# A change to a kernel

A Trainium2 kernel in raw Bass. Each change is traced through the code before it is run; then its result is given, and at the end why.

## The inputs

From the reference program:

~~~python
kernel_name = 'mk_gnn_resnorm_d1_gnn_r8_3713f8'
_drawn_inputs = setup_inputs
def setup_inputs(seed: int=0):
    np.random.seed(seed)
    _w = jnp.asarray
    def _rec_inputs():
        import jax
        import jax.numpy as jnp
        _gk = jax.random.key(seed)
        x = -0.000202 + 1 * jax.random.normal(jax.random.fold_in(_gk, 1), (6250, 128), jnp.float32)
        src = jax.random.randint(jax.random.fold_in(_gk, 2), (200000,), 0, 6250, jnp.int32)
        dst = jnp.minimum((6250 * jax.random.uniform(jax.random.fold_in(_gk, 3), (200000,)) ** 2.0).astype(jnp.int32), 49999)
        _o = jnp.argsort(dst, stable=True)
        src = src[_o]
        dst = dst[_o]
        edge_attr_64 = -7.08334e-05 + 0.999895 * jax.random.normal(jax.random.fold_in(_gk, 11), (200000, 64), jnp.float32)
        return (x, src, dst, edge_attr_64)
    x, src, dst, edge_attr_64 = _rec_inputs()
    def _L0_gnn_setup():
        import jax, jax.numpy as jnp
        import numpy as np
        N = 6250
        E = 75000
        HID = 128
        EDIM = 64
        BN_EPS = 1e-05
        key = jax.random.key(seed)
        ks = jax.random.split(key, 10)
        s = 1.0 / np.sqrt(HID)
        se = 1.0 / np.sqrt(EDIM)
        return {'x': jax.random.normal(ks[0], (N, HID), jnp.float32), 'edge_attr': jax.random.normal(ks[1], (E, EDIM), jnp.float32), 'We': jax.random.uniform(ks[2], (EDIM, HID), jnp.float32, -se, se), 'be': jnp.zeros((HID,), jnp.float32), 'W1': jax.random.uniform(ks[3], (HID, HID), jnp.float32, -s, s), 'b1': jnp.zeros((HID,), jnp.float32), 'W2': jax.random.uniform(ks[4], (HID, HID), jnp.float32, -s, s), 'b2': jnp.zeros((HID,), jnp.float32), 'gamma': jnp.ones((HID,), jnp.float32), 'beta': jnp.zeros((HID,), jnp.float32), 'eps': jnp.zeros((), jnp.float32), 'edge_index': jax.random.randint(ks[5], (2, E), 0, N, jnp.int32)}
    _L0_gnn_all = _L0_gnn_setup()
    _L0_gnn_in = {k: v for k, v in _L0_gnn_all.items() if k in ('We', 'be', 'W1', 'b1', 'W2', 'b2', 'gamma', 'beta', 'eps')}
    del _L0_gnn_all
    return {'x': x, 'src': src, 'dst': dst, 'edge_attr_64': edge_attr_64, 'L0_gnn_We': _L0_gnn_in['We'], 'L0_gnn_be': _L0_gnn_in['be'], 'L0_gnn_W1': _L0_gnn_in['W1'], 'L0_gnn_b1': _L0_gnn_in['b1'], 'L0_gnn_W2': _L0_gnn_in['W2'], 'L0_gnn_b2': _L0_gnn_in['b2'], 'L0_gnn_gamma': _L0_gnn_in['gamma'], 'L0_gnn_beta': _L0_gnn_in['beta'], 'L0_gnn_eps': _L0_gnn_in['eps']}
def setup_inputs(seed=0):
    import zlib
    import numpy as np
    out = dict(_drawn_inputs(seed))
    spreads = {'L0_gnn_be': (0.0, 0.1),
     'L0_gnn_b1': (0.0, 2.0),
     'L0_gnn_b2': (0.0, 2.0),
     'L0_gnn_gamma': (1.0, 0.2),
     'L0_gnn_beta': (0.0, 0.1)}
    factors = {}
    for name, (base, spread) in spreads.items():
        noise = np.random.default_rng([zlib.crc32(name.encode()), seed]).standard_normal(out[name].shape)
        drawn = base * np.exp(spread * noise) if base else spread * noise
        out[name] = jnp.asarray(drawn.astype(out[name].dtype))
    for name, factor in factors.items():
        out[name] = (out[name] * factor).astype(out[name].dtype)
    return out
~~~

## The kernel

This version passes the check below. Parts that the changes do not touch are left out, as marked.

~~~python
import concourse.bass as bass
from concourse import mybir
from contextlib import ExitStack
def gine_layer_kernel(
    nc: bass.Bass,
    x: bass.AP,
    xt: bass.AP,
    src_loop: bass.AP,
    src_row: bass.AP,
    src_col: bass.AP,
    dst_tiles: bass.AP,
    dst_last: bass.AP,
    eat: bass.AP,
    we: bass.AP,
    be: bass.AP,
    w1: bass.AP,
    b1: bass.AP,
    w2: bass.AP,
    b2: bass.AP,
    gamma: bass.AP,
    beta: bass.AP,
    eps: bass.AP,
    out: bass.AP,
):
# ... lines 25 to 28 left out
    ALU = mybir.AluOpType
    ACT = mybir.ActivationFunctionType
    AX = mybir.AxisListType
    P = 128
    N, HID = x.shape
    EDIM, E = eat.shape
    K = EDIM + 1
    EPS = 1e-5
    GROUP = 4
    WIN = 64
    SPAN = src_loop.shape[2] // GROUP
    PARTS = 2
    SLOTS = SPAN * PARTS
    TILES = SPAN * GROUP
    ITERS = src_loop.shape[0] // PARTS
    FULL = E // P
    REST = E - FULL * P
    GE = GROUP * P
    LOOPED = ITERS * SLOTS
    LASTT = FULL - LOOPED * GROUP
    GROUPS = LOOPED + 1
    LASTG = LOOPED
    assert 0 <= LASTT < GROUP and REST > 0
    NBLK = -(-N // P)
    BANKW = 512
    GBLK = -(-GROUPS // P)
    START = 1
    PIECE = -(-NBLK // 4)
    PIECES = [(b, min(PIECE, NBLK - b)) for b in range(0, NBLK, PIECE)]
    NQ = len(PIECES)
    SORTED = (3, 6, 9)
    STEPS = (((0, 1), ()), ((2, 3), ()), ((4, 5), ()), ((6, 7), ()), ((8, 9), ()), ((10, 11), ()),
             ((12, 13), ()), ((14, 15), ()), ((16, 17), ()), ((18, 19), (20,)))
    NS = len(SORTED)
    HALF = 2
    EDGES = HALF * P
    CAP = 32
    NPAIR = -(-NBLK // 2)
    PAIRS = 4
    NTILE = -(-NPAIR // PAIRS)
    ROTATE = 2
    LEAD = 2
    NSTEP = NS * NTILE
    FIRST = tuple(q for k in range(NS) for q in range(SLOTS) if k * NTILE in STEPS[q][0])
    GAP = tuple((FIRST[k] - FIRST[k - 1]) % SLOTS for k in range(NS))
    LOWT = 3
    LOWP = LOWT * PAIRS
    assert len(FIRST) == NS and (NPAIR - LOWP) * CAP <= 416
    FAR = 8192.0
    AHEAD = 1
    CH = 484
    EARLY = 12
    EARLY_N = EARLY * CH
    TAIL = (N - EARLY_N) // 4 * 2
    CHUNKS = [(c * CH, CH) for c in range(EARLY)] + [(EARLY_N, TAIL), (EARLY_N + TAIL, N - EARLY_N - TAIL)]
    BATCHES = [(0, 4), (4, 8), (12, 8), (20, 8), (28, 8), (36, 8), (44, 5)]
    BY_ACT = 4
    assert BATCHES[-1][0] + BATCHES[-1][1] == NBLK and N < FAR and EDGES <= 2 * P
    BANK = BANKW
    WALL = -(-N // BANK)
    SPLIT = [(0, 7), (7, WALL)]
    ctx = ExitStack()
    with ctx:
        def sb(name, shape, dt=fp32):
            return ctx.enter_context(nc.sbuf_tensor(name, shape, dt))
        def sem(name):
            return ctx.enter_context(nc.semaphore(name))
        accT = sb("accT", [HID, N + WIN])
        xT = sb("xT", [HID, N])
        ea = [sb(f"ea{h}", [K, TILES * P]) for h in range(PARTS)]
        xg = sb("xg", [P, SLOTS, GROUP, HID])
        msg = sb("msg", [P, 2, GROUP, HID])
        hot = sb("hot", [P, 2, GROUP, WIN])
        idxb = [sb(f"idxb{h}", [P, TILES], i32) for h in range(PARTS)]
        idx_last = sb("idx_last", [P, GROUP], i32)
        rel = sb("rel", [P, FULL + 1])
        base = sb("base", [P, GROUPS])
        basei = sb("basei", [P, GROUPS], i32)
        over = sb("over", [P, 2])
        overT = sb("overT", [1, 1])
        flag = sb("flag", [1, 2], i32)
        flagf = sb("flagf", [1, 4])
        iota_i = sb("iota_i", [P, P], i32)
        ident = sb("ident", [P, P])
        epsc = sb("epsc", [P, 2])
        ones = sb("ones", [P, P])
        wea = sb("wea", [K, HID])
        w1s = sb("w1s", [HID, HID])
        w2s = sb("w2s", [HID, HID])
        par = sb("par", [HID, 5])
# ... lines 119 to 160 left out
        SETS = [(halves, 4096), (halves, 4096 + SEL1 + SEL2), (spare, 4800)][0:NS]
# ... lines 162 to 168 left out
        g_xg = sb("g_xg", [P, HID])
        g_msg = sb("g_msg", [P, HID])
        g_dst = sb("g_dst", [P, 4])
        g_far = sb("g_far", [P, 2])
        ps = ctx.enter_context(nc.psum_tensor("ps", [P, 8, BANK], fp32))
        iota = ps[:, 6, 0:WIN]
        nodes = ps[:, 6, WIN:WIN + NBLK]
        cum = ps[:, 4, 416:416 + HALF * NPAIR].rearrange("p (t b) -> p t b", t=HALF)
        low_at = ps[0:NPAIR, 4, 468:468 + CAP]
        slot_at = ps[:, 4, 0:EDGES]
        found = ps[:, 5, 0:EDGES].rearrange("p (t n) -> p t n", t=HALF)
        def low_of_pairs(a, b):
            return ps[:, 4, 0:(b - a) * CAP]
        def ps_lin(k):
            return ps[:, k, :].rearrange("p (t n) -> p t n", t=GROUP)
        def ps_win():
            return ps[:, 2, 0:WIN]
        def ps_rows(p):
            return ps[:, (3, 7)[p % ROTATE], 0:3 * HID]
        s_xrow = sem("s_xrow")
        s_part = [sem("s_hi"), sem("s_mid")]
        s_rest = [sem("s_rest"), sem("s_least")]
        s_src = sem("s_src")
        s_own = sem("s_own")
        s_oh = sem("s_oh")
        s_cum = sem("s_cum")
# ... lines 195 to 209 left out
        s_small = sem("s_small")
# ... lines 211 to 213 left out
        s_idx = [sem(f"s_idx{h}") for h in range(PARTS)]
        s_xg = [sem(f"s_xg{g}") for g in range(SLOTS)]
        s_last = sem("s_last")
        s_pro = sem("s_pro")
        s_tr = sem("s_tr")
        s_we = sem("s_we")
        s_x2 = sem("s_x2")
        s_init = sem("s_init")
        s_lin = sem("s_lin")
        s_pre = sem("s_pre")
        s_msg = sem("s_msg")
        s_hot = sem("s_hot")
        s_win = sem("s_win")
        s_acc = sem("s_acc")
        s_flag = sem("s_flag")
        g_const = sem("g_const")
        g_load = sem("g_load")
        g_gat = sem("g_gat")
        g_lin = sem("g_lin")
        g_vec = sem("g_vec")
        g_sum = sem("g_sum")
        s_m1 = [sem("s_m1"), sem("r_m1")]
        s_h1 = [sem("s_h1"), sem("r_h1")]
        s_m2 = [sem("s_m2"), sem("r_m2")]
# ... lines 238 to 253 left out
        def wait_apart(eng, semaphore, value):
            eng.wait_ge(semaphore, value)
            eng.sem_inc(s_apart, 1)
        LAST = [(j, P) for j in range(LASTT)] + [(LASTT, REST)]
        LAST_E0 = LASTG * GE
        def spans(i):
            return not isinstance(i, int) or START <= i < ITERS - AHEAD
        def special(i, g):
            return g in SORTED and spans(i)
        def batch(j, k):
            return (j - START) * NS + k
        def at_step(j, p):
            return (j - START) * NSTEP + p
        def frame(i, g, x):
            q = g + LEAD + x
            return (i, q) if q < SLOTS else (i + 1, q - SLOTS)
        def starting(i, g, x):
            j, q = frame(i, g, x)
            return [(j, k) for k in range(NS) if FIRST[k] == q and spans(j)]
        def steps(i, g, x, part):
            j, q = frame(i, g, x)
            return [(j, p) for p in STEPS[q][part] if spans(j)]
        def gathered(i, g):
            if special(i, g):
                return i * (16 * (GROUP - HALF)) + 16 * (GROUP - HALF + HALF * START)
            if g in SORTED and i >= START:
                return (i + 1) * (16 * GROUP) - 16 * HALF * (ITERS - AHEAD - START)
            return (i + 1) * (16 * GROUP)
        def before(i, g):
            if isinstance(i, int):
                return gathered(i - 1, g)
            if special(i, g):
                return i * (16 * (GROUP - HALF)) + 16 * HALF * START
            return i * (16 * GROUP)
        def run(eng, iteration):
            for i in range(START + 1):
                iteration(i)
            with eng.Fori(START + 1, ITERS - AHEAD - 1) as i:
                iteration(i)
            for i in range(ITERS - AHEAD - 1, ITERS):
                iteration(i)
        def flags_at(i, g):
            return isinstance(i, int) and i == ITERS - 1 and g == 5
        def flags(eng):
            eng.wait_ge(s_flag, 2)
            return (eng.value_load(flag[0:1, 0:1], min_val=0, max_val=1),
                    eng.value_load(flag[0:1, 1:2], min_val=0, max_val=1))
        def early(i, g):
            if not isinstance(i, int) or i < ITERS - AHEAD:
                return []
            at = (i - (ITERS - AHEAD)) * SLOTS + g
            return [c for c in range(EARLY) if c * (AHEAD * SLOTS) // EARLY == at]
        LATE = (ITERS - AHEAD) * SLOTS - 2
        def bank1(c):
            return 4 if c < EARLY else 4 + c % 2
        def bank2(c):
            return 5 if c < EARLY else 6 + c % 2
        def shared(n):
            return (0, 0, 4, 0, 4, 4, 1)[n]
        def zt(b, rows):
            return ps[0:rows, b // 4 % 8, b % 4 * P:(b % 4 + 1) * P]
        @block.sync
        def _(sp):
            def load_idx(i, h):
                sp.dma_start(idxb[h][:, :], src_loop[PARTS * i + h]).then_inc(s_idx[h], 16)
            def load_ea(i, h):
                sp.dma_start(ea[h][0:EDIM, :], eat[:, bass.ds((PARTS * i + h) * (TILES * P), TILES * P)])\
                  .then_inc(s_ea[h], 16)
# ... lines 322 to 332 left out
            def iteration(i):
                if isinstance(i, int) and i == 0:
                    return
                for h in range(PARTS):
                    for g in range(h * SPAN, (h + 1) * SPAN):
                        wait_apart(sp, s_xg[g], before(i, g))
                    load_idx(i, h)
                    wait_apart(sp, s_lin, (i - 1) * SLOTS + (h + 1) * SPAN)
                    load_ea(i, h)
            run(sp, iteration)
            sp.wait_ge(s_lin, (ITERS - 1) * SLOTS + SPAN)
            sp.dma_start(ea[0][0:EDIM, 0:E - LAST_E0], eat[:, LAST_E0:E]).then_inc(s_ea[0], 16)
            sp.wait_ge(s_flag, 1)
            general = sp.value_load(flag[0:1, 0:1], min_val=0, max_val=1)
            with sp.If(general > 0):
                def tile(t, r, n):
                    wait_apart(sp, g_sum, n * len(SPLIT))
                    sp.dma_start(g_idx[0:r, :], src_col[bass.ds(t * P, r), :]).then_inc(g_load, 16)
                    sp.dma_start(g_ea[0:EDIM, 0:r], eat[:, bass.ds(t * P, r)]).then_inc(g_load, 16)
# ... lines 352 to 356 left out
            for n, (b0, nb) in enumerate(BATCHES):
# ... lines 358 to 361 left out
                if whole < nb:
                    rows = N - (b0 + whole) * P
                    sp.dma_start(out[(b0 + whole) * P:N, :], y[0:rows, b0 + whole, :]).then_inc(s_out, 16)
            sp.wait_ge(s_out, 16 * (len(BATCHES) + (N % P > 0)))
        @block.gpsimd
        def _(pool):
            pool.memset(ident[:, :], 0.0).then_inc(s_const, 1)
            pool.iota(iota_i[:, :], pattern=[[1, P]], base=0, channel_multiplier=0).then_inc(s_const, 1)
            pool.iota(node[:, :], pattern=[[P, NBLK]], base=0, channel_multiplier=1).then_inc(s_const, 1)
# ... lines 371 to 373 left out
            def gather(slot, j, rows, index, done):
                pool.indirect_dma_start(
                    out=xg[0:rows, slot, j, :], out_offset=None, in_=x,
                    in_offset=bass.IndirectOffsetOnAxis(ap=index, axis=0)).then_inc(done, 16)
            def iteration(i):
                for g in range(SLOTS):
                    h, at = divmod(g * GROUP, TILES)
                    if at == 0:
                        wait_apart(pool, s_idx[h], (i + 1) * 16)
                    if not isinstance(i, int) or i:
                        wait_apart(pool, s_pre, (i - 1) * SLOTS + g + 1)
                    for j in range(GROUP - HALF * special(i, g)):
                        gather(g, j, P, idxb[h][:, at + j:at + j + 1], s_xg[g])
            run(pool, iteration)
            pool.wait_ge(s_last, 16 * len(LAST))
            pool.wait_ge(s_pre, (ITERS - 1) * SLOTS + 1)
            for j, r in LAST:
                gather(0, j, r, idx_last[0:r, j:j + 1], s_xg[0])
            pool.wait_ge(s_flag, 1)
            general = pool.value_load(flag[0:1, 0:1], min_val=0, max_val=1)
            with pool.If(general > 0):
                pool.wait_ge(s_h2[0], EARLY)
                pool.iota(iota_all[:, 0:N].bitcast(i32), pattern=[[1, N]], base=0, channel_multiplier=0)\
                    .then_inc(g_const, 1)
                def tile(r, n):
                    wait_apart(pool, g_load, (n + 1) * 32)
                    pool.indirect_dma_start(
                        out=g_xg[0:r, :], out_offset=None, in_=x,
                        in_offset=bass.IndirectOffsetOnAxis(ap=g_idx[0:r, :], axis=0)).then_inc(g_gat, 16)
# ... lines 403 to 414 left out
        def _(act):
# ... lines 416 to 421 left out
            for j, v in enumerate((b1, b2, gamma, beta)):
                act.dma_start(par[:, j:j + 1], v).then_inc(s_small, 16)
            act.dma_start(w1s[:, :], w1).then_inc(s_small, 16)
            act.dma_start(w2s[:, :], w2).then_inc(s_small, 16)
            whole = N // P
            act.wait_ge(s_pro, 2)
# ... lines 428 to 431 left out
            act.wait_ge(s_pro, 3)
            act.activation(accT[:, 0:N], xT[:, :], ACT.Copy, scale=eps_plus1).then_inc(s_init, 1)
            act.activation(xT[:, :], xT[:, :], ACT.Copy, scale=2.0).then_inc(s_x2, 1)
            def hidden(c, z):
                act.wait_ge(s_m1[z], c + 1)
                if c >= 2:
                    act.wait_ge(s_m2[z], c - 1)
                w = CHUNKS[c][1]
                act.activation(h1[:, c % 2, 0:w], ps[:, bank1(c), 0:w], ACT.Relu, bias=b1s).then_inc(s_h1[z], 1)
            def second(c, z):
                act.wait_ge(s_m2[z], c + 1)
                c0, w = CHUNKS[c]
                act.activation(h2[:, c0:c0 + w], ps[:, bank2(c), 0:w], ACT.Identity, bias=b2s)\
                   .then_inc(s_h2[z], 1)
            def part(q, which):
                if which:
                    act.wait_ge(s_rest[0], q + 1)
                else:
                    act.wait_ge(s_xrow, 32)
                a, b = PIECES[q][0], sum(PIECES[q])
                act.activation(x3[:, a:b, which, :], xrow[:, a:b, :], ACT.Copy).then_inc(s_part[which], 1)
            def keep_slots(j, k):
                b = batch(j, k)
                act.wait_ge(s_slot, b + 1)
                if not isinstance(b, int) or b:
                    act.wait_ge(s_sel2, 2 * b)
                act.activation(slotS[:, :], slot_at, ACT.Copy).then_inc(s_slotS, 1)
            def keep_rows(j, p):
                t, n = p % NTILE, at_step(j, p)
                act.wait_ge(s_st1, n + 1)
                if not isinstance(n, int) or n >= NTILE:
                    act.wait_ge(s_join, n - NTILE + 1)
                r = min(P, (NPAIR - t * PAIRS) * CAP)
                act.activation(rows3[0:r, t, :, :].rearrange("p a h -> p (a h)"), ps_rows(p)[0:r, :], ACT.Copy)\
                   .then_inc(s_rows, 1)
            def take(j, p):
                act.wait_ge(s_join, at_step(j, p) + 1)
                act.activation(xg[:, SORTED[p // NTILE], GROUP - HALF:GROUP, :], found, ACT.Copy).then_inc(s_took, 1)
            def keep(i, g):
                for part in range(2):
                    for j, p in steps(i, g, 0, part):
                        keep_rows(j, p)
                for part in range(2):
                    for j, p in steps(i, g, -1, part):
                        if p % NTILE == NTILE - 1:
                            take(j, p)
            held = []
            def iteration(i):
                for g in range(SLOTS):
                    n = i * SLOTS + g
                    k = g % 2
                    keep(i, g)
                    act.wait_ge(s_pre, n + 1)
                    act.activation(msg[:, k, :, :], msg[:, k, :, :], ACT.Relu).then_inc(s_msg, 1)
                    if isinstance(i, int) and i == START - 1 and g < 2 * NQ:
                        part(g // 2, g % 2)
                    for j, b in starting(i, g, 3):
                        keep_slots(j, b)
                    for c in early(i, g):
                        if c == 0:
                            act.wait_ge(s_small, 16 * 6)
                        hidden(c, 0)
                        if c:
                            second(c - 1, 0)
                    if flags_at(i, g):
                        held.extend(flags(act))
            run(act, iteration)
            general, redo = held
            second(EARLY - 1, 0)
            act.wait_ge(s_pre, LASTG + 1)
            k = LASTG % 2
            act.activation(msg[:, k, 0:LASTT, :], msg[:, k, 0:LASTT, :], ACT.Relu).then_inc(s_msg, 1)
            act.activation(msg[0:REST, k, LASTT, :], msg[0:REST, k, LASTT, :], ACT.Relu).then_inc(s_msg, 1)
            with act.If(redo > 0):
                act.wait_ge(s_st, EARLY)
                for c in range(EARLY):
                    hidden(c, 1)
                    second(c, 1)
            for c in range(EARLY, len(CHUNKS)):
                hidden(c, 0)
                if c > EARLY:
                    second(c - 1, 0)
            second(len(CHUNKS) - 1, 0)
            act.wait_ge(s_bn, 1)
            act.activation(bn_sd, bn_var, ACT.Sqrt, bias=epsc[:, 0:1]).then_inc(s_sd, 1)
            act.wait_ge(s_bn, 2)
            def normed(n):
                b0, nb = BATCHES[n]
                a, b = b0 * P, min(N, (b0 + nb) * P)
                act.activation(accT[:, a:b], h2[:, a:b], ACT.Relu, scale=bn_scale, bias=bn_shift)\
                   .then_inc(s_relu[0], 1)
            def deviation(n):
                b0, nb = BATCHES[n]
                act.wait_ge(s_var, n + 1)
                act.activation(ln[:, DEV, b0:b0 + nb], ln[:, VAR, b0:b0 + nb], ACT.Sqrt, bias=epsc[:, 0:1],
                               scale=1.0 / HID).then_inc(s_lsd, 1)
            normed(0)
            normed(1)
# ... lines 530 to 543 left out
        def _(dve):
            done = [0]
            def step(ins):
                done[0] += 1
                ins.then_inc(s_pro, 1)
                dve.wait_ge(s_pro, done[0])
# ... lines 550 to 554 left out
            step(dve.tensor_scalar_add(eps_plus1, eps1, 1.0))
            dve.memset(accT[:, N:N + WIN], 0.0).then_inc(s_init, 1)
            dve.memset(ones[:, :], 1.0)
            dve.memset(lnst[:, NBLK - 1, :], 0.0)
# ... lines 559 to 591 left out
            def excess():
                step(dve.tensor_reduce(over[:, 0:1], rel[:, 0:FULL], AX.X, ALU.max))
                step(dve.tensor_tensor(over[0:REST, 0:1], over[0:REST, 0:1], rel[0:REST, FULL:FULL + 1], ALU.max))
                dve.nop().then_inc(s_tr, 1)
            def settle():
                dve.wait_ge(s_tr, 7)
                step(dve.tensor_reduce(overT[0:1, 0:1], ps[0:1, 7, 0:P], AX.X, ALU.max))
                step(dve.tensor_scalar(flagf[0:1, 0:1], overT[0:1, 0:1], float(WIN), None, ALU.is_ge))
                dve.tensor_copy(flag[0:1, 0:1], flagf[0:1, 0:1]).then_inc(s_flag, 1)
                step(dve.tensor_reduce(flagf[0:1, 1:2], base[0:1, LATE:GROUPS], AX.X, ALU.min))
                step(dve.tensor_scalar(flagf[0:1, 2:3], flagf[0:1, 1:2], float(EARLY_N), None, ALU.is_lt))
                step(dve.tensor_tensor(flagf[0:1, 3:4], flagf[0:1, 2:3], flagf[0:1, 0:1], ALU.max))
                dve.tensor_copy(flag[0:1, 1:2], flagf[0:1, 3:4]).then_inc(s_flag, 1)
            def constants():
                dve.wait_ge(s_const, 4)
                dve.tensor_tensor(tri[:, :], iota_i[:, :], node[:, 0:1].to_broadcast([P, P]), ALU.is_gt)
                dve.tensor_copy(identh[:, :], ident[:, :])
                dve.memset(onesb[:, :], 1.0)
                dve.tensor_scalar(starts[:, :], iota[:, 0:NPAIR], float(CAP), None, ALU.mult)
                dve.tensor_copy(nodeu[:, :, :], nodes[:, 0:2].unsqueeze(2).to_broadcast([P, 2, CAP]))
            def split_sources():
                dve.wait_ge(s_src, 16)
                step(dve.tensor_scalar(part_all, src_all, 0x7fffff00, 3, ALU.bitwise_and, ALU.logical_shift_right))
                step(dve.tensor_copy(start_of, part_all))
                step(dve.tensor_scalar(part_all, src_all, 255, None, ALU.bitwise_and))
                step(dve.tensor_copy(low_of, part_all))
            dve.nop().then_inc(s_tr, 1)
            def one_hot(n, k, first):
                if not first:
                    dve.wait_ge(s_win, n - 1)
                t0 = n * GROUP
                dve.tensor_tensor(
                    hot[:, k, :, :],
                    rel[:, bass.ds(t0, GROUP)].unsqueeze(2).to_broadcast([P, GROUP, WIN]),
                    iota.unsqueeze(1).to_broadcast([P, GROUP, WIN]), ALU.is_equal).then_inc(s_hot, 1)
            def add_x(i, g, n, first):
                dve.wait_ge(s_lin, n + 1)
                dve.wait_ge(s_xg[g], gathered(i, g))
                if special(i, g):
                    dve.wait_ge(s_took, batch(i, SORTED.index(g)) + 1)
                dve.tensor_tensor(msg[:, g % 2, :, :], ps_lin(g % 2), xg[:, g, :, :], ALU.add).then_inc(s_pre, 1)
            def first_tile(j, k):
                return (j * SLOTS + SORTED[k]) * GROUP + (GROUP - HALF)
            def pairs_of(j, k):
                t0 = first_tile(j, k)
                b = batch(j, k)
                if not isinstance(b, int) or b:
                    dve.wait_ge(s_slot, b)
                dve.tensor_tensor(oh[:, :, :], start_of[:, bass.ds(t0, HALF)].unsqueeze(2).to_broadcast([P, HALF, NPAIR]),
                                  starts[:, :].unsqueeze(1).to_broadcast([P, HALF, NPAIR]), ALU.is_equal)\
                   .then_inc(s_oh, 1)
            def ranks(j, b):
# ... lines 644 to 650 left out
                dve.wait_ge(s_own, k * 3 + 1)
                dve.tensor_reduce(rank[:, :], prod[:, :, :], AX.X, ALU.add).then_inc(s_own, 1)
                dve.wait_ge(s_own, k * 3 + 2)
                dve.tensor_tensor(slot[:, :], rank[:, :], start_of[:, bass.ds(t0, HALF)], ALU.add)
# ... lines 655 to 661 left out
            def spread_lows(j, k):
                b = batch(j, k)
                dve.wait_ge(s_slot, b + 1)
                dve.wait_ge(s_slotS, b + 1)
                if not isinstance(b, int) or b:
                    dve.wait_ge(s_low, 2 * b)
                dve.tensor_tensor(lows[:, :, :], low_at.unsqueeze(1).to_broadcast([NPAIR, NPAIR, CAP]),
                                  ident[0:NPAIR, 0:NPAIR].unsqueeze(2).to_broadcast([NPAIR, NPAIR, CAP]), ALU.mult)\
                   .then_inc(s_lows, 1)
            def select(j, k, part):
                b = batch(j, k)
                p0, p1 = ((0, LOWP), (LOWP, NPAIR))[part]
                t0, t1 = ((0, LOWT), (LOWT, NTILE))[part]
                if not isinstance(j, int) or j > START:
                    dve.wait_ge(s_join, at_step(j - 1, k * NTILE + t1 - 1) + 1)
                dve.wait_ge(s_low, 2 * b + part + 1)
                dve.tensor_tensor(sel1[k][:, p0:p1, :, :],
                                  low_of_pairs(p0, p1).rearrange("p (b r) -> p b r", r=CAP).unsqueeze(2)
                                  .to_broadcast([P, p1 - p0, 2, CAP]),
                                  nodeu[:, :, :].unsqueeze(1).to_broadcast([P, p1 - p0, 2, CAP]), ALU.is_equal)\
                   .then_inc(s_sel1, 1)
                dve.wait_ge(s_slotS, b + 1)
                dve.tensor_tensor(sel2[k][:, t0:t1, :], slotS[:, :].unsqueeze(1).to_broadcast([P, t1 - t0, EDGES]),
                                  nodes[:, t0:t1].unsqueeze(2).to_broadcast([P, t1 - t0, EDGES]), ALU.is_equal)\
                   .then_inc(s_sel2, 1)
            def remains(q, which):
                a, b = PIECES[q][0], sum(PIECES[q])
                dve.wait_ge(s_part[which], q + 1)
                to = xrow[:, a:b, :] if which == 0 else x3[:, a:b, 2, :]
                dve.tensor_tensor(to, xrow[:, a:b, :], x3[:, a:b, which, :], ALU.subtract)\
                   .then_inc(s_rest[which], 1)
            def add_window(n, first=False, at=None):
                if at is None:
                    at = dve.value_load(basei[0:1, bass.ds(n, 1)], min_val=0, max_val=N - 1)
                dve.wait_ge(s_win, n + 1)
                if not first:
                    dve.wait_ge(s_acc, n)
                dve.tensor_tensor(accT[:, bass.ds(at, WIN)], accT[:, bass.ds(at, WIN)], ps_win(), ALU.add)\
                   .then_inc(s_acc, 1)
            held = []
            def add_before(n, g, first, at):
                if not first or g >= 2:
                    if first and g == 2:
                        dve.wait_ge(s_init, 2)
                    add_window(n - 2, first and g == 2, at)
            def iteration(i):
                first = isinstance(i, int) and i == 0
                skip = 2 if first else 0
                _, base_of = nc.values_load_multi_w_load_instructions(
                    basei[0:1, bass.ds(i * SLOTS - 2 + skip, SLOTS - skip)], engines=[mybir.EngineType.DVE],
                    min_val=0, max_val=N - 1,
                    skip_runtime_bounds_check_because="each is the least dst of a group, a row of out")
                for g in range(SLOTS):
                    n = i * SLOTS + g
                    if special(i, g):
                        dve.wait_ge(s_rel, batch(i, SORTED.index(g)) + 1)
                    one_hot(n, g % 2, first and g < 2)
                    closing = isinstance(i, int) and i == ITERS - 1
                    if not closing:
                        add_before(n, g, first, base_of[g - skip] if g >= skip else None)
                    for j, b in starting(i, g, 0):
                        select(j, b, 1)
                    for j, b in starting(i, g, 3):
                        ranks(j, b)
                    for j, b in starting(i, g, 2):
                        spread_lows(j, b)
                    for j, b in starting(i, g, 4):
                        pairs_of(j, b)
                    for j, b in starting(i, g, 1):
                        select(j, b, 0)
                    add_x(i, g, n, first and g < 2)
                    if closing:
                        for c in early(i, g):
                            dve.wait_ge(s_m1[0], c + 1)
                        add_before(n, g, first, base_of[g - skip])
                    if isinstance(i, int) and i == START - 1:
                        if g == 0:
                            constants()
                        if g == 6:
                            dve.wait_ge(s_rest[1], 2)
                            dve.memset(rows3[:, NTILE - 1, :, :], 0.0).then_inc(s_clear, 1)
                        if g == 1:
                            split_sources()
                        if g % 2 == 0 and g < 2 * NQ:
                            remains(g // 2, 0)
                        if g % 2 and g >= 3:
                            remains((g - 3) // 2, 1)
                    for c in early(i, g):
                        if c >= 2:
                            stats(c - 2, 0)
                    if isinstance(i, int) and i == ITERS - 1:
                        if g == 0:
                            excess()
                        if g == 3:
                            settle()
                    if flags_at(i, g):
                        held.extend(flags(dve))
            def stats(c, z):
                c0, w = CHUNKS[c]
                dve.wait_ge(s_h2[z], c + 1)
                dve.bn_stats(bnst[:, c, :], h2[:, c0:c0 + w]).then_inc(s_st, 1)
            run(dve, iteration)
            general, redo = held
            n, k = LASTG, LASTG % 2
            dve.wait_ge(s_win, n - 1)
            for j, r in LAST:
                last = dve.tensor_scalar(hot[0:r, k, j, :], iota[0:r, :], rel[0:r, LOOPED * GROUP + j:LOOPED * GROUP + j + 1],
                                         None, ALU.is_equal)
            last.then_inc(s_hot, 1)
            dve.wait_ge(s_lin, n + 1)
            dve.wait_ge(s_xg[0], gathered(ITERS - 1, 0) + 16 * len(LAST))
            for j, r in LAST:
                last = dve.tensor_tensor(msg[0:r, k, j, :], ps_lin(k)[0:r, j, :], xg[0:r, 0, j, :], ALU.add)
            last.then_inc(s_pre, 1)
            add_window(n - 2)
            add_window(n - 1)
            add_window(n)
            stats(EARLY - 2, 0)
            stats(EARLY - 1, 0)
            with dve.If(general > 0):
                dve.wait_ge(s_acc, GROUPS)
                dve.memset(g_ea[EDIM:K, :], 1.0).then_inc(g_const, 1)
                dve.wait_ge(g_const, 2)
                dve.tensor_copy(iota_all[:, 0:N], iota_all[:, 0:N].bitcast(i32)).then_inc(g_const, 1)
                dve.wait_ge(g_const, 3)
                STEPS = 10
                def tile(t, g, r, n):
                    def wait(k):
                        dve.wait_ge(g_vec, n * STEPS + k)
# ... lines 791 to 798 left out
                    dve.tensor_scalar(g_dst[0:r, 1:2], g_far[0:r, 1:2], base[0:r, bass.ds(g, 1)], 1.0,
                                      ALU.add, ALU.add).then_inc(g_vec, 1)
                    wait(4)
                    dve.tensor_tensor(g_dst[0:r, 2:3], g_dst[0:r, 0:1], g_dst[0:r, 1:2], ALU.mult).then_inc(g_vec, 1)
# ... lines 803 to 807 left out
                    dve.wait_ge(g_gat, (n + 1) * 16)
                    dve.tensor_tensor(g_msg[0:r, :], ps[0:r, 7, 0:HID], g_xg[0:r, :], ALU.add).then_inc(g_vec, 1)
                    wait(7)
                    dve.tensor_scalar_max(g_msg[0:r, :], g_msg[0:r, :], 0.0).then_inc(g_vec, 1)
                    for m, (a, b) in enumerate(SPLIT):
                        dve.wait_ge(g_sum, n * len(SPLIT) + m + 1)
                        c0, c1 = a * BANK, min(N, b * BANK)
                        dve.tensor_tensor(accT[:, c0:c1], accT[:, c0:c1],
# ... lines 816 to 829 left out
            for c in range(EARLY, len(CHUNKS)):
                stats(c, 0)
            dve.wait_ge(s_st, len(CHUNKS))
            done[0] = len(CHUNKS)
            def stat(ins):
                done[0] += 1
                ins.then_inc(s_st, 1)
                dve.wait_ge(s_st, done[0])
# ... lines 838 to 844 left out
            for n in range(len(BATCHES) + 1):
# ... lines 846 to 856 left out
                if n < len(BATCHES):
# ... lines 858 to 861 left out
                    dve.tensor_tensor(m, me, mo, ALU.add)
                    dve.tensor_tensor(v, qe, qo, ALU.add).then_inc(s_stat, 1)
                if n:
                    dve.wait_ge(s_inv, n)
# ... lines 866 to 868 left out
                if n < len(BATCHES):
# ... lines 870 to 872 left out
                    dve.wait_ge(s_stat, 3 * n + 3)
                    dve.tensor_tensor(v, v, u, ALU.add).then_inc(s_var, 1)
                if n and shared(n - 1):
                    dve.wait_ge(s_shift, n)
# ... lines 877 to 882 left out
        def _(pe):
# ... lines 884 to 890 left out
            for b in range(GBLK):
                w = min(P, GROUPS - b * P)
                last = pe.matmul(ps[:, 4, b * P:b * P + w], ones[:, :], diag[:, b, 0:w], start=True, stop=True)
            last.then_inc(s_tr, 1)
            pe.wait_ge(s_tr, 5)
            pe.wait_ge(s_we, 16 * 3)
            def linear(h, at, k, tiles):
                for j, r in tiles:
                    last = pe.matmul(ps_lin(k)[0:r, j, :], ea[h][:, (at + j) * P:(at + j) * P + r], wea[:, :],
                                     start=True, stop=True)
                last.then_inc(s_lin, 1)
            def window(k, tiles):
                for j, r in tiles:
                    last = pe.matmul(ps_win(), msg[0:r, k, j, :], hot[0:r, k, j, :],
                                     start=(j == 0), stop=(j == len(tiles) - 1))
                last.then_inc(s_win, 1)
            ALL = [(j, P) for j in range(GROUP)]
            def window_of(n, k, first):
                pe.wait_ge(s_msg, n + 1)
                pe.wait_ge(s_hot, n + 1)
                if not first:
                    pe.wait_ge(s_acc, n)
                window(k, ALL)
            def count(j, k):
                b = batch(j, k)
                pe.wait_ge(s_oh, b + 1)
                if not isinstance(b, int) or b:
                    pe.wait_ge(s_sel1, 2 * b - (GAP[k] < 4))
                pe.matmul(cum[:, 0, :], tri[:, :], oh[:, 0, :], start=True, stop=True)
                pe.matmul(cum[:, 1, :], onesb[:, :], oh[:, 0, :], start=True, stop=False)
                pe.matmul(cum[:, 1, :], tri[:, :], oh[:, 1, :], start=False, stop=True).then_inc(s_cum, 1)
            def place(j, k):
                b = batch(j, k)
                pe.wait_ge(s_rank, b + 1)
                if not isinstance(b, int) or b:
                    pe.wait_ge(s_sel1, 2 * b)
                for t in range(HALF):
                    pe.matmul(slot_at[:, t * P:(t + 1) * P], slot[:, t:t + 1].to_broadcast([P, P]), identh[:, :],
                              start=True, stop=True)
                for t in range(HALF):
                    last = pe.matmul(low_at, ohlow[:, t, :], rk[:, t, :], start=(t == 0), stop=(t == HALF - 1))
                last.then_inc(s_slot, 1)
            def share_lows(j, k, part):
                b = batch(j, k)
                if part:
                    pe.wait_ge(s_sel1, 2 * b + 1)
                else:
                    pe.wait_ge(s_lows, b + 1)
                p0, p1 = ((0, LOWP), (LOWP, NPAIR))[part]
                pe.matmul(low_of_pairs(p0, p1), onesb[0:NPAIR, :], lows[:, p0:p1, :].rearrange("p b r -> p (b r)"),
                          start=True, stop=True).then_inc(s_low, 1)
            def pick(j, p):
                (k, t), n = divmod(p, NTILE), at_step(j, p)
# ... lines 944 to 947 left out
                if not isinstance(n, int) or n >= ROTATE:
                    pe.wait_ge(s_rows, n if p == 0 and NSTEP % ROTATE else n - ROTATE + 1)
                for u in range(2):
                    for c in range(PAIRS):
# ... lines 952 to 973 left out
            def gather(i, g, part):
                for j, p in steps(i, g, 0, part):
                    pick(j, p)
                if part == 0:
                    for was in range(2):
                        for j, p in steps(i, g, -1, was):
                            join(j, p)
            held = []
            def iteration(i):
                first = isinstance(i, int) and i == 0
                for g in range(SLOTS):
                    n = i * SLOTS + g
                    h, at = divmod(g * GROUP, TILES)
                    if at == 0:
                        pe.wait_ge(s_ea[h], (i + 1) * 16)
                    if not first or g >= 2:
                        pe.wait_ge(s_pre, n - 1)
                    linear(h, at, g % 2, ALL)
                    gather(i, g, 0)
                    for c in early(i, g):
                        if c == 0:
                            pe.wait_ge(s_small, 16 * 6)
                        pe.wait_ge(s_acc, n - 2)
                        first_product(c, 0)
                        if c:
                            second_product(c - 1, 0)
                    if not first or g >= 1:
                        window_of(n - 1, (g - 1) % 2, first and g < 2)
                    gather(i, g, 1)
                    for j, k in starting(i, g, 4):
                        count(j, k)
                    for j, k in starting(i, g, 1):
                        share_lows(j, k, 1)
                    for j, k in starting(i, g, 3):
                        place(j, k)
                    for j, k in starting(i, g, 2):
                        share_lows(j, k, 0)
                    if isinstance(i, int) and i == ITERS - 1 and g == 1:
                        pe.wait_ge(s_tr, 6)
                        pe.transpose(ps[0:1, 7, 0:P], over[:, 0:1], ident[:, :]).then_inc(s_tr, 1)
                    if flags_at(i, g):
                        held.extend(flags(pe))
            def first_product(c, z):
                c0, w = CHUNKS[c]
                if c:
                    pe.wait_ge(s_h1[z], min(c, EARLY))
                pe.matmul(ps[:, bank1(c), 0:w], w1s[:, :], accT[:, c0:c0 + w], start=True, stop=True)\
                  .then_inc(s_m1[z], 1)
            def second_product(c, z):
                w = CHUNKS[c][1]
                pe.wait_ge(s_h1[z], c + 1)
                if c:
                    pe.wait_ge(s_h2[z], min(c, EARLY))
                pe.matmul(ps[:, bank2(c), 0:w], w2s[:, :], h1[:, c % 2, 0:w], start=True, stop=True)\
                  .then_inc(s_m2[z], 1)
            run(pe, iteration)
            general, redo = held
            pe.wait_ge(s_ea[0], (ITERS + 1) * 16)
            pe.wait_ge(s_pre, LASTG - 1)
            linear(0, 0, LASTG % 2, LAST)
            window_of(LASTG - 1, (LASTG - 1) % 2, False)
            second_product(EARLY - 1, 0)
            pe.wait_ge(s_msg, LASTG + 2)
            pe.wait_ge(s_hot, LASTG + 1)
            pe.wait_ge(s_acc, LASTG)
            window(LASTG % 2, LAST)
            with pe.If(general > 0):
                pe.wait_ge(g_const, 3)
                pe.wait_ge(s_h2[0], EARLY)
                STEPS = 10
                def tile(r, n, first):
                    pe.wait_ge(g_load, (n + 1) * 32)
                    if not first:
                        pe.wait_ge(g_vec, n * STEPS)
                    pe.matmul(ps[0:r, 7, 0:HID], g_ea[:, 0:r], wea[:, :], start=True, stop=True).then_inc(g_lin, 1)
                    pe.wait_ge(g_vec, n * STEPS + 8)
                    for m, (a, b) in enumerate(SPLIT):
# ... lines 1051 to 1062 left out
            with pe.If(redo > 0):
                pe.wait_ge(s_acc, GROUPS)
                pe.wait_ge(s_h2[0], EARLY)
                for c in range(EARLY):
                    first_product(c, 1)
                    second_product(c, 1)
                pe.wait_ge(s_h2[1], EARLY)
            pe.wait_ge(s_acc, GROUPS)
            for c in range(EARLY, len(CHUNKS)):
                first_product(c, 0)
# ... lines 1073 to 1075 left out
            def rows(n, second):
                b0, nb = BATCHES[n]
                for b in range(b0, b0 + nb):
                    r = min(P, N - b * P)
                    of = accT if second else xT
                    last = pe.matmul(zt(b, r), of[:, b * P:b * P + r], ident[:, :], is_transpose=True,
                                     start=not second and b % 4 == 0,
                                     stop=second and (b % 4 == 3 or b == NBLK - 1))
                return last
            def x_rows(n):
                b0, nb = BATCHES[n]
                for m, (c0, cb) in enumerate(BATCHES):
                    if (c0 + cb - 1) // 4 >= b0 // 4 - 8 and c0 // 4 <= (b0 + nb - 1) // 4 - 8:
                        pe.wait_ge(s_y[m], 1 + (shared(m) > 0))
                rows(n, False)
            pe.wait_ge(s_x2, 1)
            for n in range(3):
                x_rows(n)
            pe.wait_ge(s_h2[0], len(CHUNKS))
            x_rows(3)
            for n in range(len(BATCHES)):
                if n < BY_ACT:
                    pe.wait_ge(s_relu[0], n + 1)
                else:
                    pe.wait_ge(s_relu[1], n - BY_ACT + 1)
                rows(n, True).then_inc(s_zt, 1)
                if 4 <= n + 1 < len(BATCHES):
                    x_rows(n + 1)
def kernel(**inputs):
# ... lines 1105 to 1108 left out
    P, TILES, PARTS = 128, 20, 2
    a = {k: _np.asarray(v) for k, v in inputs.items()}
    x, src, dst, ea = a["x"], a["src"], a["dst"], a["edge_attr_64"]
    E = src.shape[0]
# ... lines 1113 to 1136 left out
    for name, v in data.items():
        v = _np.ascontiguousarray(v)
        arrays[f"in_{name}"] = v
        args.append(nc.dram_tensor(f"in_{name}", v.shape, _mybir.dt.from_np(v.dtype), kind="ExternalInput").ap())
    args.append(nc.dram_tensor("out", x.shape, _mybir.dt.float32, kind="ExternalOutput").ap())
# ... lines 1142 to 1145 left out
~~~

## The check

Each version is built for the chip and then run in the instruction-level simulator with its race detector on. The run must end, and the outputs must be finite and agree with the reference within bounds. A version can fail by a data race, a semaphore race, a deadlock, NaN or inf, wrong values, a read of memory that it has not written, or a refusal by the build. The simulator fills memory that was never written with NaN and refuses most reads of bytes that still belong to an earlier tile. The race detector takes semaphore waits and drains, with what follows from them, as order. Queue order serves between TensorE's matmuls and transposes, except in the row-tile case below; on another engine it does not order a compute instruction's write after an earlier compute instruction's read, whatever the distance. It also counts as data races, when nothing orders them, two engines on one PSUM bank and 32-partition quadrant, reads included; two matmuls from different row tiles of one tiling mode into one bank and quadrant; and two Pool instructions in which different Q7 cores both read or both write the same 16 partitions, the cores being counted from each operand's start partition. A wait on an engine's compute instruction covers its earlier compute instructions. Most reads of SBUF or PSUM bytes last written under another tensor's name are refused, padding included.

## Change 1, to the kernel above

~~~diff
--- before.py
+++ after.py
@@ -99,6 +99,8 @@
         xg = sb("xg", [P, SLOTS, GROUP, HID])
         msg = sb("msg", [P, 2, GROUP, HID])
         hot = sb("hot", [P, 2, GROUP, WIN])
+        halfsum = sb("halfsum", [P, HID])
+        fold = sb("fold", [P, WIN])
         idxb = [sb(f"idxb{h}", [P, TILES], i32) for h in range(PARTS)]
         idx_last = sb("idx_last", [P, GROUP], i32)
         rel = sb("rel", [P, FULL + 1])
@@ -181,8 +183,11 @@
             return ps[:, 4, 0:(b - a) * CAP]
         def ps_lin(k):
             return ps[:, k, :].rearrange("p (t n) -> p t n", t=GROUP)
+        def ps_half(c):
+            return ps[c * WIN:(c + 1) * WIN, 2, 0:HID]
+        ps_halves = ps[:, 2, 0:HID]
         def ps_win():
-            return ps[:, 2, 0:WIN]
+            return ps[:, 2, HID:HID + WIN]
         def ps_rows(p):
             return ps[:, (3, 7)[p % ROTATE], 0:3 * HID]
         s_xrow = sem("s_xrow")
@@ -223,6 +228,9 @@
         s_pre = sem("s_pre")
         s_msg = sem("s_msg")
         s_hot = sem("s_hot")
+        s_half = sem("s_half")
+        s_halfsum = sem("s_halfsum")
+        s_fold = sem("s_fold")
         s_win = sem("s_win")
         s_acc = sem("s_acc")
         s_flag = sem("s_flag")
@@ -467,6 +475,11 @@
             def take(j, p):
                 act.wait_ge(s_join, at_step(j, p) + 1)
                 act.activation(xg[:, SORTED[p // NTILE], GROUP - HALF:GROUP, :], found, ACT.Copy).then_inc(s_took, 1)
+            def keep_halves(n, first=False):
+                act.wait_ge(s_half, n + 1)
+                if not first:
+                    act.wait_ge(s_win, n)
+                act.activation(halfsum[:, :], ps_halves, ACT.Copy).then_inc(s_halfsum, 1)
             def keep(i, g):
                 for part in range(2):
                     for j, p in steps(i, g, 0, part):
@@ -475,6 +488,8 @@
                     for j, p in steps(i, g, -1, part):
                         if p % NTILE == NTILE - 1:
                             take(j, p)
+                if not isinstance(i, int) or i or g:
+                    keep_halves(i * SLOTS + g - 1, isinstance(i, int) and i == 0 and g == 1)
             held = []
             def iteration(i):
                 for g in range(SLOTS):
@@ -497,11 +512,13 @@
                         held.extend(flags(act))
             run(act, iteration)
             general, redo = held
+            keep_halves(LASTG - 1)
             second(EARLY - 1, 0)
             act.wait_ge(s_pre, LASTG + 1)
             k = LASTG % 2
             act.activation(msg[:, k, 0:LASTT, :], msg[:, k, 0:LASTT, :], ACT.Relu).then_inc(s_msg, 1)
             act.activation(msg[0:REST, k, LASTT, :], msg[0:REST, k, LASTT, :], ACT.Relu).then_inc(s_msg, 1)
+            keep_halves(LASTG)
             with act.If(redo > 0):
                 act.wait_ge(s_st, EARLY)
                 for c in range(EARLY):
@@ -605,6 +622,7 @@
             def constants():
                 dve.wait_ge(s_const, 4)
                 dve.tensor_tensor(tri[:, :], iota_i[:, :], node[:, 0:1].to_broadcast([P, P]), ALU.is_gt)
+                dve.tensor_tensor(fold[:, :], ident[:, 0:WIN], ident[:, WIN:2 * WIN], ALU.add).then_inc(s_fold, 1)
                 dve.tensor_copy(identh[:, :], ident[:, :])
                 dve.memset(onesb[:, :], 1.0)
                 dve.tensor_scalar(starts[:, :], iota[:, 0:NPAIR], float(CAP), None, ALU.mult)
@@ -618,7 +636,7 @@
             dve.nop().then_inc(s_tr, 1)
             def one_hot(n, k, first):
                 if not first:
-                    dve.wait_ge(s_win, n - 1)
+                    dve.wait_ge(s_half, n - 1)
                 t0 = n * GROUP
                 dve.tensor_tensor(
                     hot[:, k, :, :],
@@ -763,7 +781,7 @@
             run(dve, iteration)
             general, redo = held
             n, k = LASTG, LASTG % 2
-            dve.wait_ge(s_win, n - 1)
+            dve.wait_ge(s_half, n - 1)
             for j, r in LAST:
                 last = dve.tensor_scalar(hot[0:r, k, j, :], iota[0:r, :], rel[0:r, LOOPED * GROUP + j:LOOPED * GROUP + j + 1],
                                          None, ALU.is_equal)
@@ -899,18 +917,21 @@
                     last = pe.matmul(ps_lin(k)[0:r, j, :], ea[h][:, (at + j) * P:(at + j) * P + r], wea[:, :],
                                      start=True, stop=True)
                 last.then_inc(s_lin, 1)
-            def window(k, tiles):
+            def halves_of(k, tiles):
                 for j, r in tiles:
-                    last = pe.matmul(ps_win(), msg[0:r, k, j, :], hot[0:r, k, j, :],
-                                     start=(j == 0), stop=(j == len(tiles) - 1))
-                last.then_inc(s_win, 1)
+                    last = pe.matmul(ps_half(j % 2), hot[0:r, k, j, :], msg[0:r, k, j, :],
+                                     start=(j < 2), stop=(j + 2 >= len(tiles)))
+                last.then_inc(s_half, 1)
+            def fold_halves(n):
+                pe.wait_ge(s_halfsum, n + 1)
+                pe.matmul(ps_win(), halfsum[:, :], fold[:, :], start=True, stop=True).then_inc(s_win, 1)
             ALL = [(j, P) for j in range(GROUP)]
             def window_of(n, k, first):
                 pe.wait_ge(s_msg, n + 1)
                 pe.wait_ge(s_hot, n + 1)
                 if not first:
                     pe.wait_ge(s_acc, n)
-                window(k, ALL)
+                halves_of(k, ALL)
             def count(j, k):
                 b = batch(j, k)
                 pe.wait_ge(s_oh, b + 1)
@@ -990,6 +1011,8 @@
                         pe.wait_ge(s_pre, n - 1)
                     linear(h, at, g % 2, ALL)
                     gather(i, g, 0)
+                    if not first or g >= 1:
+                        window_of(n - 1, (g - 1) % 2, first and g < 2)
                     for c in early(i, g):
                         if c == 0:
                             pe.wait_ge(s_small, 16 * 6)
@@ -997,8 +1020,6 @@
                         first_product(c, 0)
                         if c:
                             second_product(c - 1, 0)
-                    if not first or g >= 1:
-                        window_of(n - 1, (g - 1) % 2, first and g < 2)
                     gather(i, g, 1)
                     for j, k in starting(i, g, 4):
                         count(j, k)
@@ -1008,6 +1029,10 @@
                         place(j, k)
                     for j, k in starting(i, g, 2):
                         share_lows(j, k, 0)
+                    if not first or g >= 1:
+                        if first and g == 1:
+                            pe.wait_ge(s_fold, 1)
+                        fold_halves(n - 1)
                     if isinstance(i, int) and i == ITERS - 1 and g == 1:
                         pe.wait_ge(s_tr, 6)
                         pe.transpose(ps[0:1, 7, 0:P], over[:, 0:1], ident[:, :]).then_inc(s_tr, 1)
@@ -1032,11 +1057,13 @@
             pe.wait_ge(s_pre, LASTG - 1)
             linear(0, 0, LASTG % 2, LAST)
             window_of(LASTG - 1, (LASTG - 1) % 2, False)
+            fold_halves(LASTG - 1)
             second_product(EARLY - 1, 0)
             pe.wait_ge(s_msg, LASTG + 2)
             pe.wait_ge(s_hot, LASTG + 1)
             pe.wait_ge(s_acc, LASTG)
-            window(LASTG % 2, LAST)
+            halves_of(LASTG % 2, LAST)
+            fold_halves(LASTG)
             with pe.If(general > 0):
                 pe.wait_ge(g_const, 3)
                 pe.wait_ge(s_h2[0], EARLY)
~~~

### Trace

1. The hunks, in order.
 - SBUF: new `halfsum` [128,128] and `fold` [128,64], fp32.
 - PSUM bank 2: `ps_half(c)` is partitions 64c to 64c+63, columns 0:128. `ps_halves` is all 128 partitions of those columns. `ps_win` moves to columns 128:192.
 - Semaphores: `s_half`, `s_halfsum`, `s_fold`.
 - ScalarE: `keep_halves`, called at the end of `keep` and twice after `run`.
 - VectorE: `fold` is built in `constants`. `one_hot` and the last group wait on `s_half` instead of `s_win`.
 - TensorE: `window` becomes `halves_of` plus `fold_halves`. `window_of` moves ahead of the `early` loop, and `fold_halves(n - 1)` ends each slot. The tail gets both parts.

2. Sizes. E = 200000, so FULL = 1562 and REST = 64. SLOTS is 10 (SPAN 5, PARTS 2). The assert `0 <= LASTT < GROUP` with 40 tiles per iteration gives ITERS = 39, LOOPED = 390, LASTT = 2, GROUPS = 391. So `LAST = [(0,128),(1,128),(2,64)]`.

3. Is the new arithmetic right? `halves_of` computes hot.T @ msg, [64,128], with even tiles in partitions 0-63 and odd tiles in 64-127. `fold = ident[:, 0:64] + ident[:, 64:128]` holds 1 where p = w or p = w + 64. Then halfsum.T @ fold is [HID, WIN], the sum of both halves, which is what `msg.T @ hot` gave. For four tiles, start falls at j = 0, 1 and stop at j = 2, 3. For LAST, half 0 takes j = 0 and 2, and half 1 takes j = 1 alone with start and stop both set. The values agree.

4. Do two open groups in bank 2 clear each other's bits? The Trainium skill's page on PSUM says that `first_mm` clears a bank over the 32-partition quadrants written, and that groups in different quadrants of a bank are independent. Half 0 writes quadrants 0-1 and half 1 writes quadrants 2-3. The fold's start clears all four, but only after both groups have stopped, and the next halves start afresh. The outputs at partitions 0 and 64 are column tiles. All full tiles use 128 rows; the 64-row tile also begins at row 0. No fault here.

5. Bank 2 now has PE, ACT and DVE users. PE writes halves(n) after `pe.wait_ge(s_acc, n)`, so after DVE read window n-1. ACT reads after `s_half >= n+1`. PE folds after `s_halfsum >= n+1`. DVE reads after `s_win >= n+1`. Each handover carries a wait, so no collision occurs.

6. SBUF reuse. `halfsum` is overwritten only after `act.wait_ge(s_win, n)`, meaning fold(n-1) has read it; the first call skips that with nothing to protect. `hot` and `msg` slot n%2 were read by halves(n-2), covered by `dve.wait_ge(s_half, n - 1)`. `fold` is written once on DVE in slot 0, after `dve.wait_ge(s_const, 4)`, and PE waits `s_fold` at slot 1 before its first use. Later folds follow that wait on the same queue. These accesses are ordered. Growth is 768 bytes per partition; the total cannot be formed from the printed lines.

7. First trips. Slot 0: DVE does one_hot(0) and add_x(0), and ACT does relu(0), giving s_msg = 1. Slot 1: PE runs halves(0) needing s_msg 1 and s_hot 1, so s_half = 1. ACT's `keep` then calls keep_halves(0) with first set, so s_halfsum = 1. PE folds, so s_win = 1. Slot 2: DVE one_hot(2) waits s_half 1, then add_window(0) waits s_win 1, so s_acc = 1. PE halves(1) waits s_acc 1. The chain moves.

8. Middle trip, slot n in the `Fori`. DVE calls `add_before` ahead of `add_x`, because `closing` is false. It needs s_win n-1, which fold(n-2) at the end of PE slot n-1 gives. That fold needs s_halfsum n-1, from ACT slot n-1, which needs halves(n-2) from PE slot n-1. PE halves(n-1) needs s_acc n-1, from DVE slot n. ACT runs keep_rows and take before keep_halves, and a second-part pick stands after halves on PE and before the fold, so that wait runs forward. Lines inside `pick` and `join` are partly left out, so only their printed waits are followed. No cycle shows in the printed lines.

9. Does moving `window_of` ahead of the `early` loop break the last iteration, i = 38? There `closing` is true and DVE's order changes: `add_x`, then `for c in early(i, g): dve.wait_ge(s_m1[0], c + 1)`, then `add_before`. With AHEAD = 1, `at` equals g, and `c * 10 // 12 == 0` holds for c = 0 and 1. So at g = 0, n = 380, DVE must see s_m1[0] >= 2 before it adds window 378.

10. The counts entering that slot. DVE slot 379 (i = 37, not closing) added window 377, so s_acc can be 378 at most. PE slot 380 now runs linear, gather part 0, then `window_of(379, ...)`, whose `pe.wait_ge(s_acc, n)` asks for 379. Increment 379 is add_window(378), behind the s_m1 waits of step 9. `s_m1[0]` is incremented by `first_product(c, 0)`, which now sits after `window_of` in PE's program.

11. Can anything else release either side? The printed `.then_inc(s_acc, 1)` is in `add_window`, called by DVE alone, and `first_product` with z = 0 is issued by PE alone. A waiting PE instruction holds the later products back: the reorder that the skill's TensorE page describes pulls weight loads ahead, while matmuls stay in program order. In the old order, the products came first, with `pe.wait_ge(s_acc, n - 2)` = 378 already met; they raised s_m1 to 1 and then 2, DVE added window 378, and `window_of` got its 379. For c = 1, `first_product` waits on s_h1, which ACT gives in slot 380 after relu(380), and DVE's add_x(380) stands before the blocked wait. So the old order was free of the cycle, and the new one is not.

12. Remaining places. In the tail, keep_halves(389) precedes `second(EARLY - 1, 0)` on ACT, as fold(389) precedes `second_product` on PE, and keep_halves(390) follows the last relu. These agree but lie beyond the stuck slot.

13. Weighing. Steps 3 to 8 closed on printed waits. Step 10 gives a cycle: PE waits for s_acc 379 before it issues first_product(0), and DVE waits for s_m1[0] before it makes s_acc 379. It depends on no timing and is met on every schedule at slot 380. The forecast is a deadlock.

Verdict before the run: it deadlocks (chance of passing: 3 in 100).

### Result

The version deadlocked.

~~~text
DeadlockException: Deadlock detected!
simulate(): machine quiescent with 21 timeline(s) still parked — deadlock:
  Core 0: DVE waits for PE, PE waits for DVE.
  The program has branches, so an instruction said to be still to come may never run.
  Core 0: DVE is stuck at I-3018 (EventSemaphore, just before kernel.py:717): s_m1 (Sem163) is 0 and must be >= 1. PE I-5616 (Matmult, kernel.py:1045) would add 1, but comes 5 instructions after I-5610, where PE is stuck; 13 more instructions would add to it.
  Core 0: PE is stuck at I-5610 (Matmult, kernel.py:922): s_acc (Sem155) is 378 and must be >= 379. DVE I-3020 (TensorTensor, kernel.py:717) would add 1, but comes 3 instructions after I-3018, where DVE is stuck; 12 more instructions would add to it.
  Core 0: ACT is stuck at I-1587 (EventSemaphore, just before kernel.py:482): s_half (Sem151) is 379 and must be >= 380. PE I-5613 (Matmult, kernel.py:922) would add 1, but comes 3 instructions after I-5610, where PE is stuck; 11 more instructions would add to it.
  Core 0: SP is stuck at I-208 (DMACopy, kernel.py:352): s_lin (Sem147) is 381 and must be >= 385. PE I-5628 (Matmult, kernel.py:917) would add 1, but comes 13 instructions after I-5610, where PE is stuck; 9
~~~

## Trying a fix

Steps 9 to 11 found it: PE's I-5610, `window_of(379)`, needs `s_acc` 379 but has 378; DVE's I-3018 needs `s_m1` 1, and `first_product` at I-5616 is behind I-5610. ACT (`s_half`) and SP (`s_lin`, line cut) only follow.

~~~diff
--- before.py
+++ after.py
@@ -735,7 +735,5 @@
                         dve.wait_ge(s_rel, batch(i, SORTED.index(g)) + 1)
                     one_hot(n, g % 2, first and g < 2)
-                    closing = isinstance(i, int) and i == ITERS - 1
-                    if not closing:
-                        add_before(n, g, first, base_of[g - skip] if g >= skip else None)
+                    add_before(n, g, first, base_of[g - skip] if g >= skip else None)
                     for j, b in starting(i, g, 0):
                         select(j, b, 1)
@@ -749,8 +747,6 @@
                         select(j, b, 0)
                     add_x(i, g, n, first and g < 2)
-                    if closing:
-                        for c in early(i, g):
-                            dve.wait_ge(s_m1[0], c + 1)
-                        add_before(n, g, first, base_of[g - skip])
+                    for c in early(i, g):
+                        dve.wait_ge(s_m1[0], c + 1)
                     if isinstance(i, int) and i == START - 1:
                         if g == 0:
~~~

Window n-2 is added before the `s_m1` waits, so `window_of(n - 1)` gets its count and the products follow. Those waits still precede the next add to `accT`, and `add_x` precedes them, so ACT can run `hidden`. Restoring only the PE order would instead block `first_product(1)` through `keep_halves`. `LATE` 378 still covers the late windows. A fault in the unreached tail or a left-out line is the remaining risk, and a modest one. Chance of passing: 87 in 100.

The patched version passed the check.

The run confirms that adding window n - 2 before the `s_m1` waits removes the cycle and that the tail passes too; the patched version was not run on a chip. The patch cures the fault and keeps the change whole. In i = 38 the early products now follow that add, because the change puts `window_of(n - 1)`, which waits for it, ahead of them on PE. So `pe.wait_ge(s_acc, n - 2)` adds nothing there. Neither hunk was tested alone.

## Why change 1 failed

The deciding rule is in the code and the message: two in-order queues each wait for an increment that stands behind the other's wait. A chip would hang too (not run); the Trainium skill's page on debugging hangs names unsatisfiable semaphore waits as a cause.

The trace in hindsight. The forecast was right. Step 10 decided it, with steps 9 and 11 closing the loop. Recounted and holding: 39 iterations, 390 looped groups, slot 380, chunks 0 and 1, 768 bytes of growth.

Step 8 calls `join` partly left out, but no line of its body is printed; only the printed waits of `pick` could be followed. The patched version keeps the halves, the copy and the fold, so the check found no fault in what steps 3 to 8 and 12 closed. The trace named no second fault.

To carry over. When a block with a semaphore wait is moved ahead of another on one engine, check every iteration, including peeled ones where another engine uses a different order: see whether the increment it awaits stands, directly or through further engines, behind a wait for the block now placed later.
